# A change to a kernel

A Trainium2 kernel in Tile for eight cores. Each change is traced through the code before it is run; then its result is given, and at the end why.

## The inputs

From the reference program:

~~~python
kernel_name = 'mk_adj_preln_d2_adj_512_a20f2c'
~~~

The reference program's inputs, by name, type and shape, before any split over the cores:

~~~text
x: bfloat16 [4096, 512]
adj: bfloat16 [4096, 4096]
L0_gnn_W_Q: bfloat16 [512, 512]
L0_gnn_W_K: bfloat16 [512, 512]
L0_gnn_W_V: bfloat16 [512, 512]
L1_gnn_kernels: bfloat16 [8, 512, 64]
L1_gnn_attn_self: bfloat16 [8, 64]
L1_gnn_attn_neigh: bfloat16 [8, 64]
L1_gnn_biases: bfloat16 [8, 64]
~~~

## The kernel

This version passes the check below.

~~~python
import math
import concourse.bass as bass
import concourse.tile as tile
from concourse import mybir
from concourse.masks import make_identity
F32 = mybir.dt.float32
BF = mybir.dt.bfloat16
I16 = mybir.dt.int16
AF = mybir.ActivationFunctionType
OP = mybir.AluOpType
AX = mybir.AxisListType
PSUM = bass.MemoryType.PSUM
N, D, H, F = 4096, 512, 8, 64
R = 512
NT = 4
MT = 32
W65 = F + 1
FE = H * W65
PW = FE + 128
GROUPS = [list(range(8))]
LN_EPS = 1e-5
EPS = float(2.0**-52)
C_ERF = 4.0 / math.sqrt(math.pi)
def input_shard_spec():
    return {"x": (("core_a", "core_b", "hbm"), None), "adj": (("core_a", "core_b", "hbm"), None)}
def kernel(tc, ins, outs):
    nc = tc.nc
    x, adj = ins["x"], ins["adj"]
    wq, wk, wv = ins["L0_gnn_W_Q"], ins["L0_gnn_W_K"], ins["L0_gnn_W_V"]
    kern, a_self, a_neigh, bias = (
        ins["L1_gnn_kernels"], ins["L1_gnn_attn_self"], ins["L1_gnn_attn_neigh"], ins["L1_gnn_biases"],
    )
    out = outs[0]
    GATHER = "R p f -> S p R f"
    ENG = {mybir.EngineType.PE, mybir.EngineType.Activation, mybir.EngineType.DVE}
    PB = 8 * PW * 2
    HB = 24 * 1024
    EB = HB + 32 * 1024
    NB = EB + 16 * 1024
    GB = NB + 32 * 1024
    MB = GB + 4096
    BANK = 2048
    EH = 4
    with (
        tc.tile_pool(name="keep", bufs=1) as keep,
        tc.tile_pool(name="keep_a", bufs=1) as keep_a,
        tc.tile_pool(name="wk0", bufs=2) as wk0,
        tc.tile_pool(name="ps", bufs=1, space=PSUM) as ps,
    ):
        order = tc.manual_schedule(engines=ENG)
        order.__enter__()
        xl = [keep.tile([128, D], BF, name=f"xl{t}") for t in range(NT)]
        for t in range(NT):
            (nc.sync, nc.scalar)[t % 2].dma_start(out=xl[t][:], in_=x[t * 128:(t + 1) * 128, :])
        identb = keep.tile([128, 128], BF, name="identb")
        identf = keep.tile([128, 128], F32, name="identf")
        eps_t = keep.tile([128, 2], F32, name="eps_t")
        mhalf = keep.tile([128, 2], F32, name="mhalf")
        nc.vector.memset(eps_t[:], LN_EPS)
        nc.vector.memset(mhalf[:], -0.5)
        zeros = keep_a.tile([128, 512], BF, name="zeros", offset=MB + 8192)
        nc.vector.memset(zeros[:], 0.0)
        make_identity(nc, identf[:])
        nc.vector.tensor_copy(identb[:], identf[:])
        wq_s = keep_a.tile([128, 4, D], BF, name="wq_s", offset=0)
        wk_s = keep_a.tile([128, 4, D], BF, name="wk_s", offset=4096)
        wkT = keep_a.tile([128, 4, D], BF, name="wkT", offset=8192)
        hqT = keep_a.tile([128, 4, R], BF, name="hqT", offset=12288)
        hTl = keep_a.tile([128, 4, 4, 128], BF, name="hTl", offset=16384)
        hl = keep_a.tile([128, 4, D], BF, name="hl", offset=20480)
        hTp = [keep_a.tile([128, 8, 4, 128], BF, name=f"hTp{c}", offset=HB + c * 8192) for c in range(NT)]
        hnp = [keep_a.tile([128, 8, D], BF, name=f"hnp{c}", offset=NB + c * 8192) for c in range(NT)]
        gT = keep_a.tile([128, 4, R], BF, name="gT", offset=GB)
        x2 = keep.tile([128, NT, D], F32, name="x2")
        pays = [keep.tile([128, PW], BF, name=f"pay{t}") for t in range(NT)]
        biasb = keep.tile([128, H * F], BF, name="biasb")
        idx = keep.tile([128, 1], F32, name="idx")
        idn = keep.tile([128, 1], F32, name="idn")
        hidx = keep.tile([128, H], F32, name="hidx")
        selS = keep.tile([128, H], F32, name="selS")
        selN = keep.tile([128, H], F32, name="selN")
        cS = keep.tile([128, 1], F32, name="cS")
        cN = keep.tile([128, 1], F32, name="cN")
        split = keep.tile([96, R], BF, name="split")
        kcat = keep.tile([128, 4, H, F], BF, name="kcat")
        w96 = keep.tile([128, 4, 96], F32, name="w96")
        wv_s = keep.tile([128, 4, D], BF, name="wv_s")
        def ln_scalars(srcs):
            n = len(srcs)
            st = wk0.tile([128, n, 6], F32, name="st")
            mv = wk0.tile([128, n, 2], F32, name="mv")
            rs = wk0.tile([128, n], F32, name="rs")
            ve = wk0.tile([128, n], F32, name="ve")
            nm = wk0.tile([128, n], F32, name="nm")
            for i, src in enumerate(srcs):
                nc.vector.bn_stats(st[:, i, :], src)
                nc.vector.bn_aggr(mv[:, i, :], st[:, i, :])
            nc.gpsimd.tensor_tensor(ve[:], mv[:, :, 1], eps_t[:, 0:n], op=OP.add)
            nc.gpsimd.tensor_tensor(rs[:], ve[:], mhalf[:, 0:n], op=OP.pow)
            if n == 1:
                nc.gpsimd.tensor_scalar(nm[:], mv[:, :, 0], rs[:, 0:1], -1.0, op0=OP.mult, op1=OP.mult)
            else:
                nc.vector.scalar_tensor_tensor(nm[:], mv[:, :, 0], -1.0, rs[:], op0=OP.mult, op1=OP.mult)
            return [(rs[:, i:i + 1], nm[:, i:i + 1]) for i in range(n)]
        def weave(order, **gens):
            for ch in order.replace(" ", ""):
                if ch == "c":
                    with tc.high_priority():
                        next(gens[ch], None)
                else:
                    next(gens[ch], None)
        def pt_tile():
            return ps.tile([128, 8, 128], BF, name="pt", bufs=2, offset=0)
        nc.sync.dma_start(out=wk_s[:], in_=wk[:, :].rearrange("(k p) d -> p k d", p=128))
        nc.sync.dma_start(out=wq_s[:], in_=wq[:, :].rearrange("(k p) d -> p k d", p=128))
        def load_adj(t):
            adjs.append(wk0.tile([128, N], BF, name="adjt", bufs=2))
            nc.sync.dma_start(out=adjs[t][:], in_=adj[t * 128:(t + 1) * 128, :])
        att = keep_a.tile([128, 2, H * F], BF, name="att", offset=MB)
        adjs = [wk0.tile([128, N], BF, name="adjt", bufs=2)]
        nc.sync.dma_start(out=adjs[0][:], in_=adj[0:128, :])
        def wk_tr(d):
            pt = pt_tile()
            for i in range(4):
                nc.tensor.transpose(pt[:, i, :], wk_s[:, i, d * 128:(d + 1) * 128], identb[:])
            nc.scalar.copy(wkT[:, d, :], pt[:, 0:4, :].rearrange("p a b -> p (a b)"))
        for k in range(4):
            nc.sync.dma_start(
                out=kcat[:, k, :, :], in_=kern[:, k * 128:(k + 1) * 128, :].rearrange("h p f -> p h f"))
        for i, a in enumerate((a_self, a_neigh)):
            nc.sync.dma_start(
                out=att[:, i, :], in_=a[:, :].flatten().unsqueeze(0).to_broadcast([128, H * F]))
        def warm(n):
            pw = ps.tile([128, 512], F32, name="warm", offset=7 * BANK)
            for _ in range(n):
                nc.tensor.matmul(pw[:], zeros[:, 0:128], zeros[:], start=True, stop=True)
        warm(13)
        lns = ln_scalars([xl[0][:], xl[1][:]]) + ln_scalars([xl[2][:], xl[3][:]])
        for t in range(NT):
            rs, nm = lns[t]
            nc.scalar.activation(hl[:, t, :], xl[t][:], AF.Relu, bias=nm, scale=rs)
        for t in range(NT):
            pt = pt_tile()
            for k in range(4):
                nc.tensor.transpose(pt[:, k, :], hl[:, t, k * 128:(k + 1) * 128], identb[:])
            nc.vector.tensor_copy(hTl[:, t, :, :], pt[:, 0:4, :])
            warm(2)
            if t == 1:
                wk_tr(0)
        wk_tr(1)
        wk_tr(2)
        wk_tr(3)
        with tc.collective(
            replica_groups=GROUPS, shared_outs=[a[:] for a in (*hTp, *hnp)], sems=8) as cc:
            for c in range(NT):
                cc.remote_dma_broadcast_einops(
                    hTp[c][:].rearrange("p r k n -> p r (k n)"), hTl[:, c, :, :].rearrange("p k n -> p (k n)"),
                    remote_sem=cc.sems[c], repeat=GATHER)
            for c in range(NT):
                cc.remote_dma_broadcast_einops(hnp[c][:], hl[:, c, :], remote_sem=cc.sems[4 + c], repeat=GATHER)
            for c in range(NT):
                cc.wait_inc(cc.sems[c], 16, acquire=[hTp[c][:]])
            for c in range(NT):
                cc.wait_inc(cc.sems[4 + c], 16, acquire=[hnp[c][:]])
        def prep():
            nc.gpsimd.iota(
                idx[:], pattern=[[0, 1]], base=0, channel_multiplier=1, allow_small_or_imprecise_dtypes=True)
            nc.gpsimd.iota(
                hidx[:], pattern=[[1, H]], base=0, channel_multiplier=0, allow_small_or_imprecise_dtypes=True)
            for b in (32, 64):
                nc.vector.tensor_scalar(idx[b:b + 32, :], idx[b:b + 32, :], float(-b), None, op0=OP.add)
            nc.vector.tensor_scalar(idn[:], idx[:], -8.0, None, op0=OP.add)
            nc.vector.tensor_scalar(selS[:], hidx[:], idx[:, 0:1], None, op0=OP.is_equal)
            nc.vector.tensor_scalar(selN[:], hidx[:], idn[:, 0:1], None, op0=OP.is_equal)
            nc.vector.tensor_reduce(cS[:], selS[:], axis=AX.X, op=OP.add)
            nc.vector.tensor_reduce(cN[:], selN[:], axis=AX.X, op=OP.add, negate=True)
            nc.gpsimd.memset(w96[:], 0.0)
            yield
            for k in range(4):
                for i in range(2):
                    pr = keep_a.tile([128, H, F], F32, name="pr", offset=MB + 2048, bufs=2)
                    nc.gpsimd.tensor_tensor(
                        pr[:], kcat[:, k, :, :], att[:, i, :].rearrange("p (h f) -> p h f", f=F), op=OP.mult)
                    nc.vector.tensor_reduce(w96[:, k, i * 8:i * 8 + 8], pr[:], axis=AX.X, op=OP.add)
                nc.gpsimd.tensor_copy(w96[:, k, 32:48], w96[:, k, 0:16])
                nc.gpsimd.tensor_copy(w96[:, k, 64:80], w96[:, k, 0:16])
                yield
            for t in range(NT):
                nc.gpsimd.memset(pays[t][:, 0:FE], 1.0)
                nc.gpsimd.memset(pays[t][:, FE:], 0.0)
        def proj(w, src, dst):
            for d in range(4):
                pu = ps.tile([128, R], F32, name="pu", bufs=2, offset=2 * BANK)
                for k in range(4):
                    nc.tensor.matmul(pu[:], w[:, k, d * 128:(d + 1) * 128], src(k), start=k == 0, stop=k == 3)
                if d % 2 == 0:
                    nc.vector.tensor_copy(dst[:, d, :], pu[:])
                else:
                    last = nc.scalar.copy(dst[:, d, :], pu[:])
            return last
        pg = prep()
        next(pg)
        gate = proj(wq_s, lambda k: hTl[:, :, k, :], hqT)
        with tc.issue_after(gate.ins):
            adjs.append(wk0.tile([128, N], BF, name="adjt", bufs=2))
            nc.scalar.dma_start(out=adjs[1][:], in_=adj[128:256, :])
            nc.scalar.dma_start(out=wv_s[:], in_=wv[:, :].rearrange("(k p) d -> p k d", p=128))
            nc.scalar.dma_start(
                out=biasb[:], in_=bias[:, :].flatten().unsqueeze(0).to_broadcast([128, H * F]))
        proj(wkT, lambda k: hqT[:, k, :], gT)
        maskT = keep_a.tile([128, MT, R], BF, name="maskT", offset=MB)
        def masks(t):
            av = adjs[t][:].rearrange("p (r q) -> p r q", r=8)
            lo, hi = av[:, 0:4, :], av[:, 4:8, :]
            nc.vector.tensor_scalar(lo, lo, 0.0, None, op0=OP.is_gt)
            nc.vector.tensor_scalar(hi, hi, 0.0, 16.0, op0=OP.is_gt, op1=OP.mult)
            yield
            nc.vector.tensor_tensor(lo, lo, hi, op=OP.add)
            yield
            nc.vector.tensor_scalar(av[:, 2:4, :], av[:, 2:4, :], 4.0, None, op0=OP.mult)
            nc.vector.tensor_tensor(av[:, 0:2, :], av[:, 0:2, :], av[:, 2:4, :], op=OP.add)
            nc.vector.tensor_scalar(av[:, 1, :], av[:, 1, :], 2.0, None, op0=OP.mult)
            nc.vector.tensor_tensor(av[:, 0, :], av[:, 0, :], av[:, 1, :], op=OP.add)
            yield
            pt = pt_tile()
            for c in range(4):
                nc.tensor.transpose(pt[:, c, :], av[:, 0, c * 128:(c + 1) * 128], identb[:])
            packed = wk0.tile([128, 4, 128], I16, name="packed", bufs=1)
            nc.vector.tensor_copy(packed[:], pt[:, 0:4, :])
            yield
            mv = maskT[:].bitcast(I16).rearrange("p (c r) n -> p r c n", r=8)
            for r in range(8):
                nc.vector.tensor_scalar(
                    mv[:, r, :, t * 128:(t + 1) * 128], packed[:], 14 - r, 0x4000,
                    op0=OP.logical_shift_left, op1=OP.bitwise_and)
                if r in (3, 7):
                    yield
        scale = 1.0 / math.sqrt(D)
        st_ = {}
        def scores(t):
            sas = []
            mx = wk0.tile([128, 4], F32, name="mx")
            nmx = wk0.tile([128, 1], F32, name="nmx")
            sm = wk0.tile([128, 4], F32, name="sm")
            av = adjs[t][:].rearrange("p (r c n) -> p c r n", r=8, c=NT)
            st_[t] = (sas, nmx, sm, [])
            for c in range(4):
                pss = ps.tile([128, 8, 128], F32, name="pss", bufs=2, offset=4 * BANK)
                for hh in range(2):
                    for k in range(4):
                        nc.tensor.matmul(
                            pss[:, hh * 4:(hh + 1) * 4, :], gT[:, k, t * 128:(t + 1) * 128],
                            hTp[c][:, hh * 4:(hh + 1) * 4, k, :], start=k == 0, stop=k == 3)
                sa = keep_a.tile([128, 8, 128], F32, name="sa", bufs=4, offset=EB)
                sas.append(sa)
                nc.vector.tensor_tensor_reduce(
                    sa[:], pss[:], av[:, c, :, :], scale, -3.0e38, OP.mult, OP.max, mx[:, c:c + 1])
                if c == 3:
                    nc.vector.tensor_reduce(nmx[:], mx[:], axis=AX.X, op=OP.max, negate=True)
                yield
        def exp(t, c):
            sas, nmx, sm, p = st_[t]
            pc = wk0.tile([128, 8, 128], BF, name="p", bufs=4)
            p.append(pc)
            nc.scalar.activation(
                pc[:], sas[c][:], AF.Exp, bias=nmx[:, 0:1], scale=1.0, accum_out=sm[:, c:c + 1])
        def attend(t, nxt):
            p = st_[t][3]
            pu = ps.tile([128, D], F32, name="pU", offset=3 * BANK)
            st_[t] += (pu,)
            pTs = []
            def tr(c):
                pt = pt_tile()
                for r in range(8):
                    nc.tensor.transpose(pt[:, r, :], p[c][:, r, :], identb[:])
                pT = wk0.tile([128, 8, 128], BF, name="pT", bufs=3)
                nc.scalar.copy(pT[:], pt[:])
                pTs.append(pT)
            def mm(c):
                for r in range(8):
                    nc.tensor.matmul(
                        pu[:], pTs[c][:, r, :], hnp[c][:, r, :], start=c + r == 0, stop=c == 3 and r == 7)
            for c in range(5):
                if c < 4:
                    tr(c)
                    yield
                    if nxt is not None and c > 0:
                        exp(nxt, c - 1)
                if c > 0:
                    mm(c - 1)
                    yield
            if nxt is not None:
                exp(nxt, 3)
        def chain(t):
            sm, pu = st_[t][2], st_[t][4]
            rsm = wk0.tile([128, 1], F32, name="rsm")
            nc.vector.tensor_reduce(rsm[:], sm[:], axis=AX.X, op=OP.add)
            nc.vector.reciprocal(rsm[:], rsm[:])
            u = keep_a.tile([128, D], BF, name="u", offset=20736)
            nc.vector.tensor_scalar(u[:], pu[:], rsm[:, 0:1], None, op0=OP.mult)
            yield
            pt = pt_tile()
            for k in range(4):
                nc.tensor.transpose(pt[:, k, :], u[:, k * 128:(k + 1) * 128], identb[:])
            uT = keep_a.tile([128, 4, 128], BF, name="uT", offset=21760)
            nc.scalar.copy(uT[:], pt[:, 0:4, :])
            yield
            po = ps.tile([128, D], F32, name="po", offset=2 * BANK)
            for k in range(4):
                nc.tensor.matmul(po[:], uT[:, k, :], wv_s[:, k, :], start=k == 0, stop=k == 3)
            nc.vector.tensor_tensor(x2[:, t, :], po[:], xl[t][:], op=OP.add)
            ((rs, nm),) = ln_scalars([x2[:, t, :]])
            yield
            h2 = wk0.tile([128, D], F32, name="h2", bufs=1)
            nc.scalar.activation(h2[:], x2[:, t, :], AF.Relu, bias=nm, scale=rs)
            yield
            ptf = ps.tile([128, 4, 128], F32, name="ptf", offset=2 * BANK)
            for k in range(4):
                nc.tensor.transpose(ptf[:, k, :], h2[:, k * 128:(k + 1) * 128], identf[:])
            h2Tf = wk0.tile([128, 4, 128], F32, name="h2Tf", bufs=1)
            h2Tb = keep_a.tile([128, 4, 128], BF, name="h2Tb", offset=22784)
            nc.vector.tensor_copy(h2Tf[:], ptf[:])
            nc.scalar.copy(h2Tb[:], h2Tf[:])
            yield
            pa = ps.tile([96, 128], F32, name="pt", bufs=2, offset=0)
            for k in range(4):
                nc.tensor.matmul(pa[:], w96[:, k, :], h2Tf[:, k, :], start=k == 0, stop=k == 3)
            pf = ps.tile([128, D], F32, name="pf", offset=2 * BANK)
            for k in range(4):
                nc.tensor.matmul(
                    pf[:], h2Tb[:, k, :], kcat[:, k, :, :].rearrange("p h f -> p (h f)"),
                    start=k == 0, stop=k == 3)
            nc.scalar.copy(
                pays[t][:, 0:FE].rearrange("p (h w) -> p h w", w=W65)[:, :, 0:F],
                pf[:].rearrange("p (h f) -> p h f", f=F))
            sl = slice(t * 128, (t + 1) * 128)
            sp = split[:, sl]
            r1 = wk0.tile([96, 128], F32, name="r1", bufs=1)
            mid = wk0.tile([96, 128], BF, name="mid", bufs=1)
            nc.vector.tensor_copy(sp, pa[:])
            nc.vector.tensor_tensor(r1[:], pa[:], sp, op=OP.subtract)
            nc.vector.tensor_copy(mid[:], r1[:])
            nc.vector.tensor_copy(split[32:64, sl], mid[32:64, :])
            nc.vector.tensor_tensor(split[64:96, sl], r1[64:96, :], mid[64:96, :], op=OP.subtract)
            nc.vector.tensor_scalar(
                pays[t][0:96, FE:], sp, cN[0:96, 0:1], cS[0:96, 0:1], op0=OP.mult, op1=OP.add)
            yield
        pieces = [((0, 1), 0, 4), ((2, 3), 0, 4), ((4, 5), 0, 4), ((6,), 0, 4), ((7,), 0, 3), ((7,), 3, 1)]
        full = [(g, min(3, MT - g), 0, NT) for g in range(0, MT, 3)]
        late = [(0, 12, 3, 1), (12, 12, 3, 1), (24, 3, 0, NT), (27, 3, 0, NT), (30, 2, 0, NT)]
        first = [(g, 4, 0, 2) for g in range(0, 16, 4)]
        second = [(0, 8, 2, 1), (8, 8, 2, 1)] + [(g, 2, 0, 3) for g in range(16, 24, 2)]
        early = [
            [(h, *g) for h in (0, 1) for g in first] + [(h, *g) for h in range(2, EH) for g in first],
            [(h, *g) for h in range(2, EH) for g in second] + [(h, *g) for h in (0, 1) for g in second],
        ]
        accs, rsels = {}, {}
        stage, pend, fresh, nz = [], [], set(), [0]
        def rsel_for(h, lo, hi):
            if h not in rsels:
                rsels[h] = keep_a.tile([96, R], BF, name="rsel", bufs=4, offset=EB + 12288)
            nc.vector.tensor_scalar(
                rsels[h][:, lo:hi], split[:, lo:hi], selS[0:96, h:h + 1], selN[0:96, h:h + 1],
                op0=OP.mult, op1=OP.add)
        def group_z(h, j0, n, t0, nt, one_bank, first, last):
            w = nt * 128
            e = keep_a.tile([128, 3 * R], BF, name="e", bufs=3, offset=HB + 2 * PB)
            ev = e[:, 0:n * w].rearrange("p (n w) -> p n w", w=w)
            if one_bank:
                sub = 512 // w
                for i in range(0, n, sub):
                    k = min(sub, n - i)
                    z = ps.tile([128, 512], F32, name="ze", bufs=3, offset=4 * BANK)
                    for q in range(k):
                        j = j0 + i + q
                        nc.tensor.matmul(
                            z[:, q * w:(q + 1) * w], payall[j // 8][0:96, j % 8, FE:],
                            rsels[h][:, t0 * 128:t0 * 128 + w], start=True, stop=True)
                    nc.scalar.activation(
                        e[:, i * w:(i + k) * w], z[:, 0:k * w], AF.Derivative_Erf)
            else:
                z = ps.tile([128, 3 * 512], F32, name=f"z{nz[0] % 2}", offset=(4 * BANK, 0)[nz[0] % 2])
                nz[0] += 1
                zv = z[:, 0:n * w].rearrange("p (n w) -> p n w", w=w)
                zs = [z[:, i * w:(i + 1) * w] for i in range(n)]
                for i in range(n):
                    j = j0 + i
                    nc.tensor.matmul(
                        zs[i], payall[j // 8][0:96, j % 8, FE:], rsels[h][:, t0 * 128:t0 * 128 + w],
                        start=True, stop=True)
                nc.scalar.activation(ev, zv, AF.Derivative_Erf)
            stage.append((h, j0, n, t0, nt, ev, first, last))
        def group_mask():
            h, j0, n, t0, nt, ev, first, last = stage.pop(0)
            w = nt * 128
            m = keep_a.tile([128, 3 * R], BF, name="m", bufs=4, offset=EB)
            mv = m[:, 0:n * w].rearrange("p (n w) -> p n w", w=w)
            nc.vector.tensor_tensor(mv, ev, maskT[:, j0:j0 + n, t0 * 128:t0 * 128 + w], op=OP.mult)
            pend.append((h, j0, n, t0, nt, mv, first, last))
        def acc_of(h, t):
            if h < 2:
                bank, n, slot = (7, 6, h * 3 + t) if t < 3 else (3, 2, h)
            elif h < EH and not part:
                bank, n, slot = 3, 6, (h - 2) * 3 + t
            else:
                bank, n, slot = (3, 7)[h % 2], NT, t
            if bank not in accs:
                accs[bank] = ps.tile([128, n, W65], F32, name=f"acc{bank}", offset=bank * BANK)
                fresh.add(bank)
            return bank, accs[bank], slot
        def group_main():
            h, j0, n, t0, nt, mv, first, last = pend.pop(0)
            for i in range(n):
                j = j0 + i
                for q in range(nt):
                    bank, acc, slot = acc_of(h, t0 + q)
                    nc.tensor.matmul(
                        acc[:, slot, :], mv[:, i, q * 128:(q + 1) * 128],
                        payall[j // 8][:, j % 8, h * W65:(h + 1) * W65],
                        start=bank in fresh, stop=last and i == n - 1, skip_group_check=True)
                    fresh.discard(bank)
            return h if last else None
        def flush(keep_n):
            while len(stage) > min(1, keep_n):
                group_mask()
            while len(pend) > max(keep_n - 1, 0):
                done = group_main()
                if done is not None:
                    fin.append(finish(done))
            for f in list(fin):
                if next(f, 1) or keep_n == 0:
                    for _ in f:
                        pass
                    fin.remove(f)
        def finish(h):
            if h < 2:
                segs = [(accs[7][:, h * 3:h * 3 + 3, :], 0, 3), (accs[3][:, h:h + 1, :], 3, 1)]
                if h == 1:
                    accs.clear()
            else:
                acc = accs[(3, 7)[h % 2]]
                segs = [(acc[:], 0, NT)]
            if h < H - 1:
                if h != 1:
                    yield 0
                accs.pop((3, 7)[h % 2], None) if h > 1 else None
            if 2 <= h < EH:
                total = keep_a.tile([128, NT, W65], F32, name="total", offset=22784)
                nc.vector.tensor_tensor(
                    total[:, 0:3, :], acc[:, 0:3, :], part[0][:, (h - 2) * 3:(h - 1) * 3, :], op=OP.add)
                nc.vector.tensor_copy(total[:, 3, :], acc[:, 3, :])
                segs = [(total[:], 0, NT)]
                yield 0
            den = wk0.tile([128, NT], F32, name="den")
            y = keep_a.tile([128, NT, F], F32, name="y", bufs=2, offset=20736)
            hs = slice(h * F, (h + 1) * F)
            for i, (heads, p0, pn) in enumerate(pieces):
                if h not in heads:
                    continue
                dst = mine[i][:, :, heads.index(h), :]
                ps_, pe = p0, p0 + pn
                if h == H - 1:
                    segs = [(acc[:, ps_:pe, :], ps_, pn)]
                for a, t, n in segs:
                    nc.vector.tensor_scalar(den[:, t:t + n], a[:, :, F], EPS * C_ERF, None, op0=OP.add)
                nc.vector.reciprocal(den[:, ps_:pe], den[:, ps_:pe])
                if h not in (1, H - 1):
                    yield 0
                if pn == 1:
                    nc.vector.scalar_tensor_tensor(
                        y[:, ps_, :], acc[:, ps_, 0:F], den[:, ps_:pe], biasb[:, hs], op0=OP.mult, op1=OP.add)
                else:
                    for a, t, n in segs:
                        nc.vector.tensor_tensor(
                            y[:, t:t + n, :], a[:, :, 0:F], den[:, t:t + n].unsqueeze(2).to_broadcast([128, n, F]),
                            op=OP.mult)
                    if h != H - 1:
                        yield 0
                    nc.vector.tensor_tensor(
                        y[:, ps_:pe, :], y[:, ps_:pe, :], biasb[:, hs].unsqueeze(1).to_broadcast([128, pn, F]),
                        op=OP.add)
                    if h != H - 1:
                        yield 0
                nc.vector.scalar_tensor_tensor(
                    dst, y[:, ps_:pe, :], 0.0, x2[:, ps_:pe, hs], op0=OP.max, op1=OP.add)
                if h == heads[-1]:
                    ship(i)
                while h == H - 1 and not closing:
                    yield 0
        s0, s1, s2, s3 = (scores(t) for t in range(4))
        m0, m1, m2, m3 = (masks(t) for t in range(4))
        a0, a1, a2, a3 = attend(0, 1), attend(1, 2), attend(2, 3), attend(3, None)
        c0, c1, c2, c3 = (chain(t) for t in range(4))
        weave("sspspsp", s=s0, p=pg)
        for c in range(4):
            exp(0, c)
        weave("sspmsmp", s=s1, m=m0, p=pg)
        weave("ttstmttm", t=a0, s=s1, m=m0)
        load_adj(2)
        weave("tmtmnttn", t=a0, m=m0, n=m1)
        order.__exit__(None, None, None)
        weave("cscscsttcs", s=s2, c=c0, t=a1)
        weave("tnctnt", t=a1, c=c0, n=m1)
        load_adj(3)
        weave("tncttntt", t=a1, c=c0, n=m1)
        weave("cscscsttcs", s=s3, c=c1, t=a2)
        payall = [
            keep_a.tile([128, 8, PW], BF, name=f"payall{t}", offset=(0, PB, HB, HB + PB)[t]) for t in range(NT)]
        with tc.collective(
            replica_groups=GROUPS, shared_outs=[a[:] for a in payall], sems=4) as cc:
            def send(t):
                cc.remote_dma_broadcast_einops(payall[t][:], pays[t][:], remote_sem=cc.sems[t], repeat=GATHER)
            def recv(t):
                cc.wait_inc(cc.sems[t], 16, acquire=[payall[t][:]])
            send(0)
            weave("tcmtmtcmtmtmtmtt", t=a2, c=c1, m=m2)
            dummy = wk0.tile([128, 1], F32, name="dummy")
            nc.scalar.activation(dummy[:], st_[3][2][:, 0:1], AF.Derivative_Erf)
            send(1)
            recv(0)
            recv(1)
            fin, part, closing = [], [], []
            def early_groups():
                for lo, hi, groups in ((0, 256, early[0]), (256, 384, early[1])):
                    for h in range(EH):
                        rsel_for(h, lo, hi)
                    for g in groups:
                        group_z(*g, True, False, False)
                        flush(3)
                        if groups is early[1] and g[0] < 2 and not part and all(q[0] < 2 for q in stage + pend):
                            sums = keep.tile([128, 6, W65], F32, name="sums")
                            nc.vector.tensor_copy(sums[:], accs.pop(3)[:])
                            part.append(sums)
                        yield
            eg = early_groups()
            weave("cttneectneectnteeecteneeectteeeecee", t=a3, c=c2, n=m3, e=eg)
            send(2)
            recv(2)
            weave("cncnenceeeceeceec", c=c3, n=m3, e=eg)
            for _ in eg:
                pass
            for g in (s0, s1, s2, s3, c0, c1, c2, c3, a0, a1, a2, a3, m0, m1, m2, m3, pg):
                assert not list(g)
            order = tc.manual_schedule(engines=ENG)
            order.__enter__()
            send(3)
            recv(3)
        every = [
            keep_a.tile([128, 8, pn * len(g) * F], BF, name=f"every{i}", offset=NB + 4096 * g[0] + 1024 * p0)
            for i, (g, p0, pn) in enumerate(pieces)]
        mine = [
            keep_a.tile([128, pn, len(g), F], BF, name=f"mine{i}", offset=GB + 512 * g[0] + 128 * p0)
            for i, (g, p0, pn) in enumerate(pieces)]
        with tc.collective(
            replica_groups=GROUPS, shared_outs=[a[:] for a in every], sems=len(pieces)) as cc:
            def ship(i):
                cc.remote_dma_broadcast_einops(
                    every[i][:], mine[i][:].rearrange("p t h f -> p (t h f)"), remote_sem=cc.sems[i], repeat=GATHER)
            for h in range(EH):
                rsel_for(h, 384, 512)
            work = [(0, g) for g in late[0:2]] + [(1, g) for g in late[0:2]]
            work += [(0, g) for g in late[2:]] + [(1, g) for g in late[2:]]
            work += [(h, g) for h in range(2, EH) for g in late]
            work += [(h, g) for h in range(EH, H - 1) for g in full]
            last = [(g, min(6, MT - g), 0, 2) for g in range(0, MT, 6)]
            last += [(0, 12, 2, 1), (12, 12, 2, 1), (24, 8, 2, 1)]
            tail = [(0, 12, 3, 1), (12, 12, 3, 1), (24, 4, 3, 1), (28, 4, 3, 1)]
            for h, g in work + [(H - 1, g) for g in last]:
                if g[0] == 24 and EH - 2 < h < H - 1:
                    rsel_for(h + 1, 0, R)
                group_z(h, *g, False, False, g[0] + g[1] == MT and (h < H - 1 or g[2] == 2))
                flush(3)
            for g in tail:
                group_z(H - 1, *g, False, False, False)
                flush(3)
            closing.append(1)
            flush(0)
            for i, (g, p0, pn) in enumerate(pieces):
                cc.wait_inc(cc.sems[i], 16, acquire=[every[i][:]])
                cols = out[:, g[0] * F:(g[-1] + 1) * F].rearrange("(r t p) d -> p r t d", r=8, p=128)
                src = every[i][:].rearrange("p r (t d) -> p r t d", t=pn)
                if pn == NT:
                    nc.sync.dma_start(
                        out=cols.rearrange("p r t d -> p (r t) d"), in_=src.rearrange("p r t d -> p (r t) d"))
                else:
                    for q in range(pn):
                        nc.sync.dma_start(out=cols[:, :, p0 + q, :], in_=src[:, :, q, :])
        order.__exit__(None, None, None)
~~~

## The check

Each version is built for the chip and then run in the instruction-level simulator with its race detector on. The run must end, and the outputs must be finite and agree with the reference within bounds. A version can fail by a data race, a semaphore race, a deadlock, NaN or inf, wrong values, a read of memory that it has not written, or a refusal by the build. The simulator fills memory that was never written with NaN and refuses most reads of bytes that still belong to an earlier tile. Tile gives a tile its slot at its first write; tiles of one tag take their slots in the order in which the code first writes them, while other ready work may be reordered; a deadlock over slots is found when the kernel is built.

## Change 1, to the kernel above

~~~diff
--- before.py
+++ after.py
@@ -145,11 +145,6 @@
                 nc.tensor.transpose(pt[:, k, :], hl[:, t, k * 128:(k + 1) * 128], identb[:])
             nc.vector.tensor_copy(hTl[:, t, :, :], pt[:, 0:4, :])
             warm(2)
-            if t == 1:
-                wk_tr(0)
-        wk_tr(1)
-        wk_tr(2)
-        wk_tr(3)
         with tc.collective(
             replica_groups=GROUPS, shared_outs=[a[:] for a in (*hTp, *hnp)], sems=8) as cc:
             for c in range(NT):
@@ -188,7 +183,7 @@
             for t in range(NT):
                 nc.gpsimd.memset(pays[t][:, 0:FE], 1.0)
                 nc.gpsimd.memset(pays[t][:, FE:], 0.0)
-        def proj(w, src, dst):
+        def proj(w, src, dst, between=None):
             for d in range(4):
                 pu = ps.tile([128, R], F32, name="pu", bufs=2, offset=2 * BANK)
                 for k in range(4):
@@ -197,10 +192,12 @@
                     nc.vector.tensor_copy(dst[:, d, :], pu[:])
                 else:
                     last = nc.scalar.copy(dst[:, d, :], pu[:])
+                if between is not None:
+                    between(d)
             return last
         pg = prep()
         next(pg)
-        gate = proj(wq_s, lambda k: hTl[:, :, k, :], hqT)
+        gate = proj(wq_s, lambda k: hTl[:, :, k, :], hqT, wk_tr)
         with tc.issue_after(gate.ins):
             adjs.append(wk0.tile([128, N], BF, name="adjt", bufs=2))
             nc.scalar.dma_start(out=adjs[1][:], in_=adj[128:256, :])
@@ -345,7 +342,7 @@
             nc.vector.tensor_scalar(
                 pays[t][0:96, FE:], sp, cN[0:96, 0:1], cS[0:96, 0:1], op0=OP.mult, op1=OP.add)
             yield
-        pieces = [((0, 1), 0, 4), ((2, 3), 0, 4), ((4, 5), 0, 4), ((6,), 0, 4), ((7,), 0, 3), ((7,), 3, 1)]
+        pieces = [((0, 1), 0, 4), ((2, 3), 0, 4), ((4, 5), 0, 4), ((6, 7), 0, 3), ((6, 7), 3, 1)]
         full = [(g, min(3, MT - g), 0, NT) for g in range(0, MT, 3)]
         late = [(0, 12, 3, 1), (12, 12, 3, 1), (24, 3, 0, NT), (27, 3, 0, NT), (30, 2, 0, NT)]
         first = [(g, 4, 0, 2) for g in range(0, 16, 4)]
@@ -362,7 +359,7 @@
             nc.vector.tensor_scalar(
                 rsels[h][:, lo:hi], split[:, lo:hi], selS[0:96, h:h + 1], selN[0:96, h:h + 1],
                 op0=OP.mult, op1=OP.add)
-        def group_z(h, j0, n, t0, nt, one_bank, first, last):
+        def group_z(h, j0, n, t0, nt, one_bank, last):
             w = nt * 128
             e = keep_a.tile([128, 3 * R], BF, name="e", bufs=3, offset=HB + 2 * PB)
             ev = e[:, 0:n * w].rearrange("p (n w) -> p n w", w=w)
@@ -389,14 +386,14 @@
                         zs[i], payall[j // 8][0:96, j % 8, FE:], rsels[h][:, t0 * 128:t0 * 128 + w],
                         start=True, stop=True)
                 nc.scalar.activation(ev, zv, AF.Derivative_Erf)
-            stage.append((h, j0, n, t0, nt, ev, first, last))
+            stage.append((h, j0, n, t0, nt, ev, last))
         def group_mask():
-            h, j0, n, t0, nt, ev, first, last = stage.pop(0)
+            h, j0, n, t0, nt, ev, last = stage.pop(0)
             w = nt * 128
             m = keep_a.tile([128, 3 * R], BF, name="m", bufs=4, offset=EB)
             mv = m[:, 0:n * w].rearrange("p (n w) -> p n w", w=w)
             nc.vector.tensor_tensor(mv, ev, maskT[:, j0:j0 + n, t0 * 128:t0 * 128 + w], op=OP.mult)
-            pend.append((h, j0, n, t0, nt, mv, first, last))
+            pend.append((h, j0, n, t0, nt, mv, last))
         def acc_of(h, t):
             if h < 2:
                 bank, n, slot = (7, 6, h * 3 + t) if t < 3 else (3, 2, h)
@@ -409,7 +406,7 @@
                 fresh.add(bank)
             return bank, accs[bank], slot
         def group_main():
-            h, j0, n, t0, nt, mv, first, last = pend.pop(0)
+            h, j0, n, t0, nt, mv, last = pend.pop(0)
             for i in range(n):
                 j = j0 + i
                 for q in range(nt):
@@ -417,33 +414,38 @@
                     nc.tensor.matmul(
                         acc[:, slot, :], mv[:, i, q * 128:(q + 1) * 128],
                         payall[j // 8][:, j % 8, h * W65:(h + 1) * W65],
-                        start=bank in fresh, stop=last and i == n - 1, skip_group_check=True)
+                        start=bank in fresh, stop=last is not None and i == n - 1, skip_group_check=True)
                     fresh.discard(bank)
-            return h if last else None
+            return None if last is None else (h, last)
         def flush(keep_n):
             while len(stage) > min(1, keep_n):
                 group_mask()
             while len(pend) > max(keep_n - 1, 0):
                 done = group_main()
                 if done is not None:
-                    fin.append(finish(done))
+                    fin.append(finish(*done))
             for f in list(fin):
                 if next(f, 1) or keep_n == 0:
                     for _ in f:
                         pass
                     fin.remove(f)
-        def finish(h):
+        def finish(h, i):
+            heads, p0, pn = pieces[i]
+            pe = p0 + pn
+            hs = slice(h * F, (h + 1) * F)
             if h < 2:
                 segs = [(accs[7][:, h * 3:h * 3 + 3, :], 0, 3), (accs[3][:, h:h + 1, :], 3, 1)]
                 if h == 1:
                     accs.clear()
             else:
-                acc = accs[(3, 7)[h % 2]]
-                segs = [(acc[:], 0, NT)]
-            if h < H - 1:
-                if h != 1:
-                    yield 0
-                accs.pop((3, 7)[h % 2], None) if h > 1 else None
+                bank = (3, 7)[h % 2]
+                acc = accs[bank]
+                if pe == NT:
+                    accs.pop(bank)
+                segs = [(acc[:, p0:pe, :], p0, pn)]
+            rush = h == 1 or pn == 1
+            if not rush:
+                yield 0
             if 2 <= h < EH:
                 total = keep_a.tile([128, NT, W65], F32, name="total", offset=22784)
                 nc.vector.tensor_tensor(
@@ -453,40 +455,28 @@
                 yield 0
             den = wk0.tile([128, NT], F32, name="den")
             y = keep_a.tile([128, NT, F], F32, name="y", bufs=2, offset=20736)
-            hs = slice(h * F, (h + 1) * F)
-            for i, (heads, p0, pn) in enumerate(pieces):
-                if h not in heads:
-                    continue
-                dst = mine[i][:, :, heads.index(h), :]
-                ps_, pe = p0, p0 + pn
-                if h == H - 1:
-                    segs = [(acc[:, ps_:pe, :], ps_, pn)]
+            dst = mine[i][:, :, heads.index(h), :]
+            for a, t, n in segs:
+                nc.vector.tensor_scalar(den[:, t:t + n], a[:, :, F], EPS * C_ERF, None, op0=OP.add)
+            nc.vector.reciprocal(den[:, p0:pe], den[:, p0:pe])
+            if not rush:
+                yield 0
+            if pn == 1:
+                nc.vector.scalar_tensor_tensor(
+                    y[:, p0, :], acc[:, p0, 0:F], den[:, p0:pe], biasb[:, hs], op0=OP.mult, op1=OP.add)
+            else:
                 for a, t, n in segs:
-                    nc.vector.tensor_scalar(den[:, t:t + n], a[:, :, F], EPS * C_ERF, None, op0=OP.add)
-                nc.vector.reciprocal(den[:, ps_:pe], den[:, ps_:pe])
-                if h not in (1, H - 1):
-                    yield 0
-                if pn == 1:
-                    nc.vector.scalar_tensor_tensor(
-                        y[:, ps_, :], acc[:, ps_, 0:F], den[:, ps_:pe], biasb[:, hs], op0=OP.mult, op1=OP.add)
-                else:
-                    for a, t, n in segs:
-                        nc.vector.tensor_tensor(
-                            y[:, t:t + n, :], a[:, :, 0:F], den[:, t:t + n].unsqueeze(2).to_broadcast([128, n, F]),
-                            op=OP.mult)
-                    if h != H - 1:
-                        yield 0
                     nc.vector.tensor_tensor(
-                        y[:, ps_:pe, :], y[:, ps_:pe, :], biasb[:, hs].unsqueeze(1).to_broadcast([128, pn, F]),
-                        op=OP.add)
-                    if h != H - 1:
-                        yield 0
-                nc.vector.scalar_tensor_tensor(
-                    dst, y[:, ps_:pe, :], 0.0, x2[:, ps_:pe, hs], op0=OP.max, op1=OP.add)
-                if h == heads[-1]:
-                    ship(i)
-                while h == H - 1 and not closing:
-                    yield 0
+                        y[:, t:t + n, :], a[:, :, 0:F], den[:, t:t + n].unsqueeze(2).to_broadcast([128, n, F]),
+                        op=OP.mult)
+                yield 0
+                nc.vector.tensor_tensor(
+                    y[:, p0:pe, :], y[:, p0:pe, :], biasb[:, hs].unsqueeze(1).to_broadcast([128, pn, F]), op=OP.add)
+                yield 0
+            nc.vector.scalar_tensor_tensor(
+                dst, y[:, p0:pe, :], 0.0, x2[:, p0:pe, hs], op0=OP.max, op1=OP.add)
+            if h == heads[-1]:
+                ship(i)
         s0, s1, s2, s3 = (scores(t) for t in range(4))
         m0, m1, m2, m3 = (masks(t) for t in range(4))
         a0, a1, a2, a3 = attend(0, 1), attend(1, 2), attend(2, 3), attend(3, None)
@@ -519,13 +509,13 @@
             send(1)
             recv(0)
             recv(1)
-            fin, part, closing = [], [], []
+            fin, part = [], []
             def early_groups():
                 for lo, hi, groups in ((0, 256, early[0]), (256, 384, early[1])):
                     for h in range(EH):
                         rsel_for(h, lo, hi)
                     for g in groups:
-                        group_z(*g, True, False, False)
+                        group_z(*g, True, None)
                         flush(3)
                         if groups is early[1] and g[0] < 2 and not part and all(q[0] < 2 for q in stage + pend):
                             sums = keep.tile([128, 6, W65], F32, name="sums")
@@ -546,10 +536,10 @@
             send(3)
             recv(3)
         every = [
-            keep_a.tile([128, 8, pn * len(g) * F], BF, name=f"every{i}", offset=NB + 4096 * g[0] + 1024 * p0)
+            keep_a.tile([128, 8, pn * len(g) * F], BF, name=f"every{i}", offset=NB + 4096 * g[0] + 1024 * p0 * len(g))
             for i, (g, p0, pn) in enumerate(pieces)]
         mine = [
-            keep_a.tile([128, pn, len(g), F], BF, name=f"mine{i}", offset=GB + 512 * g[0] + 128 * p0)
+            keep_a.tile([128, pn, len(g), F], BF, name=f"mine{i}", offset=GB + 512 * g[0] + 128 * p0 * len(g))
             for i, (g, p0, pn) in enumerate(pieces)]
         with tc.collective(
             replica_groups=GROUPS, shared_outs=[a[:] for a in every], sems=len(pieces)) as cc:
@@ -561,19 +551,22 @@
             work = [(0, g) for g in late[0:2]] + [(1, g) for g in late[0:2]]
             work += [(0, g) for g in late[2:]] + [(1, g) for g in late[2:]]
             work += [(h, g) for h in range(2, EH) for g in late]
-            work += [(h, g) for h in range(EH, H - 1) for g in full]
-            last = [(g, min(6, MT - g), 0, 2) for g in range(0, MT, 6)]
-            last += [(0, 12, 2, 1), (12, 12, 2, 1), (24, 8, 2, 1)]
-            tail = [(0, 12, 3, 1), (12, 12, 3, 1), (24, 4, 3, 1), (28, 4, 3, 1)]
-            for h, g in work + [(H - 1, g) for g in last]:
-                if g[0] == 24 and EH - 2 < h < H - 1:
+            work += [(h, g) for h in range(EH, H - 2) for g in full]
+            for h in (H - 2, H - 1):
+                work += [(h, (g, min(6, MT - g), 0, 2)) for g in range(0, MT, 6)]
+                work += [(h, (g, n, 2, 1)) for g, n in ((0, 12), (12, 12), (24, 8))]
+            work += [(H - 2, (g, n, 3, 1)) for g, n in ((0, 12), (12, 12), (24, 8))]
+            work += [(H - 1, (g, n, 3, 1)) for g, n in ((0, 12), (12, 12), (24, 4), (28, 4))]
+            for q, (h, g) in enumerate(work):
+                if g[0] == 24 and EH - 2 < h < H - 1 and h + 1 not in rsels:
                     rsel_for(h + 1, 0, R)
-                group_z(h, *g, False, False, g[0] + g[1] == MT and (h < H - 1 or g[2] == 2))
+                last = None
+                if g[0] + g[1] == MT:
+                    last = next((
+                        i for i, (heads, p0, pn) in enumerate(pieces)
+                        if h in heads and p0 + pn == g[2] + g[3]), None)
+                group_z(h, *g, False, last)
                 flush(3)
-            for g in tail:
-                group_z(H - 1, *g, False, False, False)
-                flush(3)
-            closing.append(1)
             flush(0)
             for i, (g, p0, pn) in enumerate(pieces):
                 cc.wait_inc(cc.sems[i], 16, acquire=[every[i][:]])
~~~

### Trace

**1. Hunks, in order.**
- a: the `wk_tr` calls leave the `hTl` loop and the lines after it (tag `pt`, banks 0-1; `wk_s`, `wkT`).
- b: `proj` gains `between`; the first `proj` passes `wk_tr`.
- c: `pieces` shrinks from six to five; heads 6 and 7 share entries 3 and 4.
- d: `first` is dropped, and `last` becomes a piece index or None in `group_z`, `group_mask` and `group_main`.
- e: `flush` and `finish(h, i)` handle one piece per generator; the pop of `accs` moves before the first yield.
- f: `closing` goes; early groups pass `None`.
- g: offsets of `every` and `mine` scale by `len(g)`.
- h: `work` interleaves heads 6 and 7; `rsel_for` is guarded.

**2. Moved transposes.** Is `wkT` complete before it is read? The first `proj` runs d = 0..3 and calls `between(d)` after each evacuation, so all four slices `wkT[:, d, :]` are written before `proj(wkT, ...)` is written in the code. `wk_tr(d)` reads `wk_s`, loaded by an earlier DMA, and `identb`. Its PSUM is `pt`: 8*128*2 = 2048 bytes, two slots, banks 0 and 1. `pu` has banks 2 and 3, `warm` bank 7. No bank is shared. `wkT` occupies bytes 8192-12288 of `keep_a`; `hqT` begins at 12288 and `hTp` at 24576, so a later first write meets no other tile.

**3. `gate`.** `last` is the ACT copy for d=3, set before `between(3)`. The ACT program order is gate, copy of `wkT` slice 3, then the DMAs that `issue_after` places behind gate. Every edge points backwards, so no cycle forms. `return last` still returns that copy, not one from `wk_tr`.

**4. Argument counts.** Early: `group_z(*g, True, None)` with g of five items gives seven arguments, matching `h, j0, n, t0, nt, one_bank, last`. Late: `group_z(h, *g, False, last)` is 1+4+2 = 7. The stage and pend tuples have seven items and are unpacked as seven. Could piece 0 be taken for "not last"? `stop=last is not None` and `None if last is None else (h, last)` test identity, so 0 survives.

**5. Which group ends a piece.** Heads 0-5: only (30,2,0,4) reaches MT = 32, with t-end 4, giving pieces 0,0,1,1,2,2. Head 6: (30,2,0,2) has t-end 2 and matches nothing; (24,8,2,1) has t-end 3, piece 3; (24,8,3,1) has t-end 4, piece 4. Head 7: the same, with (28,4,3,1) closing piece 4. Each (head, piece) gets exactly one `finish`. The columns j cover 0..31 for t = 0,1 (0,6,12,18,24 of six, 30 of two), for t = 2 and for t = 3. Nothing is summed twice.

**6. Space in `every` and `mine`.** `every3`: 8*3*2*64*2 = 6144 bytes from NB+24576 to NB+30720. `every4`: offset 24576 + 1024*3*2 = 30720, size 2048, end 32768. `mine3`: GB+3072, 768 bytes, end 3840; `mine4`: 3072+128*3*2 = 3840, 256 bytes, end 4096 = MB-GB. No overlap. The output uses `cols[:, :, p0 + q, :]` with 128 columns, and `src[:, :, q, :]` has d = 128, since `mine` is ordered t, h, f. The layout agrees.

**7. Accumulator banks across the interleave.** Head 6 uses bank 3, head 7 bank 7. `finish(6, 3)` has pe = 3, so `accs[3]` stays for the tail; the tail's `acc_of(6, 3)` finds the same tile, not fresh. Is slot 3 correct without a start? The first matmul of head 6 has start and clears the written bits of the whole bank (the Trainium skill's PSUM page: one `first_mm` clears the 2 KiB bank on the quadrants written). No write touches the columns of slot 3 until the tail, so its first matmul overwrites and the rest add. Head 7 runs in the other bank and clears nothing in bank 3. The z tiles are in banks 4-6 and 0-2.

**8. Earlier pop.** Could a new acc tile be written before old reads are issued? `finish(4)` pops bank 3 at its first next, and reads `acc` in the second (den) and third (product). Bank 3's next writer, head 6, comes after head 5's eleven groups. `finish(5)` pops bank 7; head 7 follows nine groups of head 6. `finish(2)` reads `acc` on its second next; head 4 is five groups away. `finish(3)` precedes head 5 by eleven. For head 1, `rush` makes den and product run in the same next as `accs.clear()`, before any `group_main` of head 2; `finish(0)`, started three flushes earlier, has made its last PSUM read at its third next. All old reads come first.

**9. Tail, flush by flush.** Call head 7's t=2 closing group A, head 6's tail B1-B3, head 7's tail C1-C4. `flush(3)` leaves one in stage and two in pend, so a group's matmuls are issued three flushes later. Flush B3: main A, `finish(7,3)` yields. C1: main B1, den and reciprocal. C2: main B2, product. C3: main B3, bias add; `finish(6,4)` is appended and runs to its end, since `rush` with pn = 1 meets no yield. C4: main C1, then the last op of `finish(7,3)` and `ship(3)`. `flush(0)`: C2-C4, `finish(7,4)`, `ship(4)`.
Was every byte of `mine3` written before `ship(3)`? `finish(6,3)` needs five nexts and starts three flushes into head 7's nine groups, so it ends long before. `mine4` gets head 6 at C3 and head 7 before `ship(4)`.

**10. Slots of `y` and `den` in that tail.** `y` has two slots. `y(7,3)` is first written at C2 and last read at C4; `y(6,4)` takes the other slot at C3 and is read there. `y(7,4)` comes after C4 and takes a slot whose reads are already written earlier, since those of `y(7,3)` and `y(6,4)` both are. The first-write order is 7-3, 6-4, 7-4, with the releases of 7-3 and 6-4 ahead of the first write of 7-4 in code. `den`: (7,3) ends at C2, (6,4) lives in C3. No wait points forward. The pn = 1 path writes `y[:, 3, :]` and `den[:, 3:4]`, and reads just those, as fp32 operands on VectorE with one tensor from PSUM.

**11. `rsel`.** `rsel_for(7)` fires at head 6's (24,6,0,2); the guard skips the later two groups with g[0] = 24. Tile 7 reuses the slot of rsel 3, whose readers are finished in code order; rsel 6 keeps its own slot through the tail. For heads 3, 4 and 5 the guard is true once each, so rsels 4, 5 and 6 are written before use.

**12. Sizes of z and e.** (g,6,0,2): 6*256 = 1536 elements, exactly `3 * R`; each matmul's 256 fp32 lie within one bank. (24,8,2,1): 1024 elements. They fit.

**13. Semaphores.** `sems=len(pieces)` is five; ships 0-4 each use their own, and the closing loop waits once per index for 16. No increment is shared and none is missing.

**14. Weighing.** No fault was met. The riskiest new access is the tail's accumulation into slot 3 of head 6's bank after `finish(6, 3)` has read slots 0-2; `if pe == NT: accs.pop(bank)` keeps that tile alive, and the single start of head 6 keeps its bits right. The forecast is that the version passes.

Verdict before the run: it passes the check (chance of passing: 90 in 100).

### Result

The version passed the check.

## Why change 1 passed

A near version deadlocked:

~~~text
concourse.bass_interp.DeadlockException: Deadlock detected!
Tile every4_1999 (needed by I-2005, InstRemoteDMABroadcastHostgenTriggerAnt from kernel.py::544) is waiting for a slot of tag 'offset=101376 bytes=2048 bufs=1 align_bytes=32' of pool 'keep_a' (bufs=1); live tiles on the bytes of that tag's free slots: every3_1998.
Tile mine4_2004 (needed by I-3531, InstTensorScalarPtr from kernel.py::476) is waiting for a slot of tag 'offset=109952 bytes=256 bufs=1 align_bytes=32' of pool 'keep_a' (bufs=1); live tiles on the bytes of that tag's free slots: mine3_2003.
[cut]
~~~

From that version to this one:

~~~diff
--- before.py
+++ after.py
@@ -537,8 +537,8 @@
             recv(3)
         every = [
-            keep_a.tile([128, 8, pn * len(g) * F], BF, name=f"every{i}", offset=NB + 4096 * g[0] + 1024 * p0)
+            keep_a.tile([128, 8, pn * len(g) * F], BF, name=f"every{i}", offset=NB + 4096 * g[0] + 1024 * p0 * len(g))
             for i, (g, p0, pn) in enumerate(pieces)]
         mine = [
-            keep_a.tile([128, pn, len(g), F], BF, name=f"mine{i}", offset=GB + 512 * g[0] + 128 * p0)
+            keep_a.tile([128, pn, len(g), F], BF, name=f"mine{i}", offset=GB + 512 * g[0] + 128 * p0 * len(g))
             for i, (g, p0, pn) in enumerate(pieces)]
         with tc.collective(
~~~

It holds because the last two tiles of each list lie end to end. Entry 3 of `pieces` is now `((6, 7), 0, 3)`, two heads wide, so its tiles are twice as wide as one head's. With `* len(g)`, `every3` fills 98304 to 104448 and `every4` 104448 to 106496, which is `GB`. `mine3` fills 109568 to 110336 and `mine4` 110336 to 110592, which is `MB`.

The near version kept the one-head step, `1024 * p0` and `128 * p0`. That puts `every4` at 101376 and `mine4` at 109952, the two offsets in its message, inside `every3` and `mine3`, which the message names as live.

The rule is the message's: a tile's first write waits while another live tile holds its bytes. Neither wait could end. Head 6 writes `mine4` in the flush before head 7's last write of `mine3` and `ship(3)`, and the manual order likely fixes this on the Vector engine. `every3` is released only after its output DMA, while the trigger that needs `every4` stands early; likely all of `every` is claimed when the collective opens.

In the original kernel, entries 4 and 5 held head 7 alone, so `len(g)` was 1 and the unscaled step was right.

On a chip. No chip run of this version is shown, and a pass in the simulator leaves that open.

The trace in hindsight. The forecast was right. Step 6 decided it: it computed 6144 and 2048 bytes for `every`, 768 and 256 for `mine`, and the ends 32768 and 4096, all of which recount. Step 9 supplies the order that made the overlap of `mine3` and `mine4` fatal in the near version: head 6 writes `mine4` at C3, before `ship(3)` at C4. Step 14 ranks slot 3 of head 6's bank as the riskiest access, while the near version broke at step 6's offsets; that ranking was not wrong about this version. The pass settles, for the simulator, the doubts about the kept bank, the earlier pop and the moved transposes. Step 3 rests on how `issue_after` and the manual order act on ScalarE.

To carry over. When pieces with hand-placed offsets are merged so that one tile holds more heads, recompute each following offset with the new width. Overlapping tiles that must be live together make the build deadlock.
